# Reordering of the per-head-pair pipeline: next pair's K projection ahead of the current pair's closing stage, with renumbered PSUM ring fills and semaphore waits

A Trainium2 kernel in raw Bass, reviewed for correctness before it was run.

## The reference

~~~python
import numpy as np
import jax
import jax.numpy as jnp
def _softmax(x, axis=-1):
    return jax.nn.softmax(x, axis=axis)
def _gelu(x):
    return jax.nn.gelu(x, approximate=True)
def _silu(x):
    return jax.nn.silu(x)
def _sigmoid(x):
    return jax.nn.sigmoid(x)
def _layernorm(x, axis=-1, eps=1e-05):
    m = jnp.mean(x, axis=axis, keepdims=True)
    v = jnp.var(x, axis=axis, keepdims=True)
    return (x - m) / jnp.sqrt(v + eps)
def _scatter_add(tgt, idx, src, axis=0):
    return tgt.at[idx].add(src)
def _segment_sum(src, seg, n):
    return jax.ops.segment_sum(src, seg, n)
kernel_name = 'mk_adaln_d1_jaxref_r8_953152'
def setup_inputs(seed: int=0):
    np.random.seed(seed)
    _w = jnp.asarray
    def _L0_attn_setup():
        import jax, jax.numpy as jnp
        import numpy as np
        B, T, HID = (2, 256, 256)
        NKH, NVH = (16, 32)
        DK, DV = (128, 128)
        R = NVH // NKH
        KDIM, VDIM = (NKH * DK, NVH * DV)
        CONV_K = 4
        EPS = 1e-06
        def _silu(x):
            return x * jax.nn.sigmoid(x)
        def _l2norm(x, eps=1e-06):
            return x * jax.lax.rsqrt(jnp.sum(x * x, axis=-1, keepdims=True) + eps)
        key = jax.random.key(seed)
        ks = jax.random.split(key, 8)
        w = lambda k, shape, sc=0.02: jax.random.normal(k, shape, jnp.float32) * sc
        return {'hidden_states': jax.random.normal(ks[0], (B, T, HID), jnp.float32), 'W_qkvz': w(ks[1], (HID, 2 * KDIM + 2 * VDIM)), 'W_ba': w(ks[2], (HID, 2 * NVH)), 'conv_w': w(ks[3], (2 * KDIM + VDIM, CONV_K), 0.1), 'dt_bias': jnp.ones((NVH,), jnp.float32), 'A_log': jax.random.normal(ks[4], (NVH,), jnp.float32), 'norm_weight': jnp.ones((DV,), jnp.float32), 'W_out': w(ks[5], (VDIM, HID))}
    _L0_attn_in = _L0_attn_setup()
    def _L0_ffn_setup():
        import jax, jax.numpy as jnp
        import numpy as np
        TOP_K = 4
        key = jax.random.key(seed)
        ks = jax.random.split(key, 8)
        B, S, D, E, H, HS = (2, 256, 256, 16, 128, 512)
        scaled = lambda k, shape, fan: jax.random.normal(k, shape, jnp.float32) * fan ** (-0.5)
        return {'x': jax.random.normal(ks[0], (B, S, D), jnp.float32), 'w_router': scaled(ks[1], (D, E), D), 'we1': scaled(ks[2], (E, D, H), D), 'we3': scaled(ks[3], (E, D, H), D), 'we2': scaled(ks[4], (E, H, D), H), 'ws1': scaled(ks[5], (D, HS), D), 'ws3': scaled(ks[6], (D, HS), D), 'ws2': scaled(ks[7], (HS, D), HS)}
    _L0_ffn_in = _L0_ffn_setup()
    _L0_c = _w((lambda *s: np.random.randn(*s).astype(np.float32) * 0.05)(1, 256))
    _L0_wmod = _w((lambda *s: np.random.randn(*s).astype(np.float32) * 0.05)(256, 6 * 256) * 256 ** (-0.5))
    _d = {'L0_attn_hidden_states': _L0_attn_in['hidden_states'], 'L0_attn_W_qkvz': _L0_attn_in['W_qkvz'], 'L0_attn_W_ba': _L0_attn_in['W_ba'], 'L0_attn_conv_w': _L0_attn_in['conv_w'], 'L0_attn_dt_bias': _L0_attn_in['dt_bias'], 'L0_attn_A_log': _L0_attn_in['A_log'], 'L0_attn_norm_weight': _L0_attn_in['norm_weight'], 'L0_attn_W_out': _L0_attn_in['W_out'], 'L0_ffn_w_router': _L0_ffn_in['w_router'], 'L0_ffn_we1': _L0_ffn_in['we1'], 'L0_ffn_we3': _L0_ffn_in['we3'], 'L0_ffn_we2': _L0_ffn_in['we2'], 'L0_ffn_ws1': _L0_ffn_in['ws1'], 'L0_ffn_ws3': _L0_ffn_in['ws3'], 'L0_ffn_ws2': _L0_ffn_in['ws2'], 'L0_c': _L0_c, 'L0_wmod': _L0_wmod}
    _x0 = _d['L0_attn_hidden_states']
    _d['L0_attn_hidden_states'] = jax.random.normal(jax.random.fold_in(jax.random.key(seed), 1), (1, 1024, 256), dtype=_x0.dtype)
    del _x0
    return _d
def reference(L0_attn_hidden_states, L0_attn_W_qkvz, L0_attn_W_ba, L0_attn_conv_w, L0_attn_dt_bias, L0_attn_A_log, L0_attn_norm_weight, L0_attn_W_out, L0_ffn_w_router, L0_ffn_we1, L0_ffn_we3, L0_ffn_we2, L0_ffn_ws1, L0_ffn_ws3, L0_ffn_ws2, L0_c, L0_wmod):
    def _L0_attn_ref(hidden_states, W_qkvz, W_ba, conv_w, dt_bias, A_log, norm_weight, W_out):
        import jax, jax.numpy as jnp
        import numpy as np
        B, T, HID = (2, 256, 256)
        NKH, NVH = (16, 32)
        DK, DV = (128, 128)
        R = NVH // NKH
        KDIM, VDIM = (NKH * DK, NVH * DV)
        CONV_K = 4
        EPS = 1e-06
        def _silu(x):
            return x * jax.nn.sigmoid(x)
        def _l2norm(x, eps=1e-06):
            return x * jax.lax.rsqrt(jnp.sum(x * x, axis=-1, keepdims=True) + eps)
        Bv, Tv = hidden_states.shape[:2]
        qkvz = hidden_states @ W_qkvz
        ba = hidden_states @ W_ba
        qkvz = qkvz.reshape(Bv, Tv, NKH, 2 * DK + 2 * R * DV)
        q, k, v, z = jnp.split(qkvz, [DK, 2 * DK, 2 * DK + R * DV], axis=3)
        v = v.reshape(Bv, Tv, NVH, DV)
        z = z.reshape(Bv, Tv, NVH, DV)
        ba = ba.reshape(Bv, Tv, NKH, 2 * R)
        b, a = jnp.split(ba, 2, axis=3)
        b = b.reshape(Bv, Tv, NVH)
        a = a.reshape(Bv, Tv, NVH)
        mixed = jnp.concatenate([q.reshape(Bv, Tv, KDIM), k.reshape(Bv, Tv, KDIM), v.reshape(Bv, Tv, VDIM)], axis=-1)
        xp = jnp.pad(mixed, ((0, 0), (CONV_K - 1, 0), (0, 0)))
        conv = sum((xp[:, j:j + Tv, :] * conv_w[:, j] for j in range(CONV_K)))
        conv = _silu(conv)
        q, k, v = jnp.split(conv, [KDIM, 2 * KDIM], axis=-1)
        q = q.reshape(Bv, Tv, NKH, DK)
        k = k.reshape(Bv, Tv, NKH, DK)
        v = v.reshape(Bv, Tv, NVH, DV)
        beta = jax.nn.sigmoid(b)
        g = -jnp.exp(A_log) * jax.nn.softplus(a + dt_bias)
        alpha = jnp.exp(g)
        q = jnp.repeat(q, R, axis=2)
        k = jnp.repeat(k, R, axis=2)
        q = _l2norm(q) * DK ** (-0.5)
        k = _l2norm(k)
        def step(S, inp):
            q_t, k_t, v_t, a_t, b_t = inp
            S = S * a_t[..., None, None]
            err = jnp.einsum('bhkv,bhk->bhv', S, k_t)
            v_new = (v_t - err) * b_t[..., None]
            S = S + k_t[..., None] * v_new[..., None, :]
            o = jnp.einsum('bhkv,bhk->bhv', S, q_t)
            return (S, o)
        tm = lambda x: jnp.swapaxes(x, 0, 1)
        S0 = jnp.zeros((Bv, NVH, DK, DV), hidden_states.dtype)
        _, o = jax.lax.scan(step, S0, (tm(q), tm(k), tm(v), tm(alpha), tm(beta)))
        o = jnp.swapaxes(o, 0, 1)
        og = o * _silu(z)
        og = og * jax.lax.rsqrt(jnp.mean(og * og, axis=-1, keepdims=True) + EPS) * norm_weight
        return og.reshape(Bv, Tv, VDIM) @ W_out
    def _L0_ffn_ref(x, w_router, we1, we3, we2, ws1, ws3, ws2):
        import jax, jax.numpy as jnp
        import numpy as np
        TOP_K = 4
        B, S, D = x.shape
        T = B * S
        E = w_router.shape[1]
        xt = x.reshape(T, D)
        probs = jax.nn.softmax(xt @ w_router, axis=-1)
        top_w, top_i = jax.lax.top_k(probs, TOP_K)
        top_w = top_w / jnp.sum(top_w, axis=-1, keepdims=True)
        cw = jnp.zeros((T, E), xt.dtype).at[jnp.arange(T)[:, None], top_i].add(top_w)
        g = jax.nn.silu(jnp.einsum('td,edh->teh', xt, we1)) * jnp.einsum('td,edh->teh', xt, we3)
        g = g * cw[:, :, None]
        moe_out = jnp.einsum('teh,ehd->td', g, we2)
        shared = jax.nn.silu(xt @ ws1) * (xt @ ws3) @ ws2
        k = TOP_K
        out = shared / (k + 1) + moe_out * (k / (k + 1))
        return out.reshape(B, S, D)
    x = L0_attn_hidden_states
    mod = (_silu(L0_c) @ L0_wmod).reshape(L0_c.shape[0], 6, 1, -1)
    sa, ca, ga, sb, cb, gb = (mod[:, 0], mod[:, 1], mod[:, 2], mod[:, 3], mod[:, 4], mod[:, 5])
    ga = (2 * (ga >= 0) - 1) * jnp.maximum(jnp.abs(ga), 0.25)
    gb = (2 * (gb >= 0) - 1) * jnp.maximum(jnp.abs(gb), 0.25)
    h = _layernorm(x, axis=-1) * (1 + ca) + sa
    x = x + ga * _L0_attn_ref(h, L0_attn_W_qkvz, L0_attn_W_ba, L0_attn_conv_w, L0_attn_dt_bias, L0_attn_A_log, L0_attn_norm_weight, L0_attn_W_out)
    h = _layernorm(x, axis=-1) * (1 + cb) + sb
    x = x + gb * _L0_ffn_ref(h, L0_ffn_w_router, L0_ffn_we1, L0_ffn_we3, L0_ffn_we2, L0_ffn_ws1, L0_ffn_ws3, L0_ffn_ws2)
    return x
_drawn_inputs = setup_inputs
def setup_inputs(seed=0):
    import zlib
    import numpy as np
    out = dict(_drawn_inputs(seed))
    spreads = {'L0_attn_dt_bias': (1.0, 0.6), 'L0_attn_norm_weight': (1.0, 0.6)}
    factors = {'L0_attn_W_qkvz': 6.731,
     'L0_attn_W_ba': 8.0,
     'L0_attn_conv_w': 6.639,
     'L0_attn_A_log': 8.0,
     'L0_attn_W_out': 6.786,
     'L0_ffn_w_router': 13.09,
     'L0_ffn_ws1': 5.772,
     'L0_ffn_ws3': 5.485,
     'L0_ffn_ws2': 5.493,
     'L0_ffn_we1': 4.691,
     'L0_ffn_we3': 4.378,
     'L0_ffn_we2': 4.399}
    for name, (base, spread) in spreads.items():
        noise = np.random.default_rng([zlib.crc32(name.encode()), seed]).standard_normal(out[name].shape)
        drawn = base * np.exp(spread * noise) if base else spread * noise
        out[name] = jnp.asarray(drawn.astype(out[name].dtype))
    for name, factor in factors.items():
        out[name] = (out[name] * factor).astype(out[name].dtype)
    return out
~~~

## The kernel before

This version passed the check below.

Parts that the change does not touch are left out, as marked.

~~~python
import numpy as np
import concourse.bass as bass
from concourse import mybir
from contextlib import ExitStack
F32 = mybir.dt.float32
ALU = mybir.AluOpType
ACT = mybir.ActivationFunctionType
AX = mybir.AxisListType
T, D = 1024, 256
C = 128
NC = T // C
KT = D // 128
NP = 16
NH = 2 * NP
PW = 768
QCOL, KCOL, VCOL, ZCOL = 0, 128, 256, 512
NE, NS, TOPK = 16, 4, 4
HB = 64
BB = 16
LEVELS = 2
UG = 8
NU = 2 * NC
FILLS = 42
RING = 4
NT = NE + NS
MFILLS = 8
F_PROJ, F_NK, F_KK, F_NQ, F_V1, F_Z, F_KT, F_X1, F_LEVEL = 0, 6, 7, 11, 12, 14, 18, 20, 22
F_LAST = F_LEVEL + 6 * LEVELS
F_VT = F_LAST + 2
BASE_YIELDS = (1, 3, 5, 7, 8, 9, 10, 11, 12, 13, 14)
C_ID, C_ID64, C_MASK = 0, 128, 192
C_ONE = C_MASK + HB * LEVELS
C_ID16 = C_ONE + 1
C_BASE = C_ID16 + BB
C_PLACE = C_BASE + 2 * BB
C_N = C_PLACE + HB
def turns(k):
    return 1 if k < BB // 2 - 1 else 2
class Count:
    def __init__(self, sem, per):
# ... lines 41 to 43 left out
def adaln_block(nc, x, w_qkvz, w_ba, conv_w, dt_bias, a_log, norm_w, w_out, w_router, we1, we3, we2,
                ws1, ws3, ws2, c_in, wmod, consts, d_alpha, d_last, out):
    ctx = ExitStack()
    with ctx:
        def sb(name, shape):
            return ctx.enter_context(nc.sbuf_tensor(name, shape, F32))
        def sem(name):
            return ctx.enter_context(nc.semaphore(name))
# ... lines 52 to 93 left out
        bank = [ctx.enter_context(nc.psum_tensor(f"bank{i}", [128, 512], F32)) for i in range(8)]
        KSB, XRB, QSB, OGB = bank[4], bank[5], bank[6], bank[7]
# ... lines 96 to 107 left out
        steps = {}
        def link(eng, name, ins):
            steps[name] = steps.get(name, 0) + 1
            ins.then_inc(flag(name), 1)
            eng.wait_ge(flag(name), steps[name])
        def hold(eng, name):
            eng.sem_inc(flag(name), 1)
        w_in = [counted(f"w_loaded{i}", 16) for i in range(2)]
# ... lines 116 to 146 left out
        f_step = counted("scale_steps", 3 * NC)
        w13_in = [counted(f"w13_loaded{i}", 32) for i in range(2)]
        w2_in = [counted(f"w2_loaded{i}", 16) for i in range(2)]
        mfull = counted("moe_bank_filled", MFILLS)
        sg_ready = counted("silu_gate_ready", 2)
        g_ready = counted("hidden_ready", 2)
        cwe_ready = counted("weights_ready", 1)
        down_done = counted("down_added", NC)
        def drained(f):
            if f < F_NK:
                return x_copied, f - F_PROJ + 1
            if f == F_NK:
                return nk_ready, 1
            if f < F_NQ:
                return am_ready, f - F_KK + 1
            if f == F_NQ:
                return nk_ready, 2
            if f < F_Z:
                return x_copied, 6 + f - F_V1 + 1
            if f < F_KT:
                return z_ready, f - F_Z + 1
            if f < F_X1:
                return km_done, f - F_KT + 1
            if f < F_LEVEL:
                return x1_copied, f - F_X1 + 1
            if f < F_LAST:
                return inv, 1 + f - F_LEVEL + 1
            if f < F_VT:
                return last_copied, f - F_LAST + 1
            if f < F_VT + 4:
                return vp_done, f - F_VT + 1
            return last_copied, 2 + f - F_VT - 4 + 1
        def ring(f, par):
            return bank[(f + FILLS * par) % RING]
        def projection(t, q):
            return F_PROJ + 2 * t + q if t < 3 else F_V1 + q
        def pairs(eng, early, front, scan):
            def whole(part):
                for _ in part:
                    pass
            def both(n, before, m, par, after):
                def parts():
                    yield from front(n, m, par)
                    if after is not None:
                        yield from early(n + 1, after, 1 - par)
                work = parts()
                scan(before, 1 - par, lambda: next(work, None))
                whole(work)
            whole(early(0, 0, 0))
            whole(front(0, 0, 0))
            whole(early(1, 0, 1))
            with eng.Fori(0, NP // 2 - 1) as i:
                both(i * 2 + 1, i * 2, i, 1, i + 1)
                both(i * 2 + 2, i * 2 + 1, i + 1, 0, i + 1)
            both(NP - 1, NP - 2, NP // 2 - 1, 1, None)
            scan(NP - 1, 1, lambda: None)
        w_v = w_qkvz.rearrange("(k p) m -> p k m", p=128)
        wo_v = w_out.rearrange("(h p) m -> p h m", p=128)
        cw_v = conv_w.rearrange("(t p) j -> p t j", p=128)
        x_v = x.rearrange("b (c p) d -> p (b c) d", p=128)
# ... lines 207 to 225 left out
        WP = NE + TOPK
# ... lines 227 to 239 left out
        BAB, MODB, GATEB = bank[4], bank[5], bank[6]
        block = ctx.enter_context(nc.Block())
        @block.sync
        def _(sp):
# ... lines 244 to 251 left out
            def weights(n, par):
                m = n if isinstance(n, int) else None
                if m is None:
                    sp.wait_ge(full.sem, full.at(n, F_KT - 2 * FILLS))
                    hold(sp, "sp_held")
                sp.dma_start(wq[par][:, :, :], w_v[:, :, bass.ds(n * PW, PW)]).then_inc(w_in[par].sem, 16)
                if m is None:
                    sp.wait_ge(conv_done.sem, conv_done.at(n, -4))
                    hold(sp, "sp_held")
                sp.dma_start(cw[par][:, 0:1, :], cw_v[:, bass.ds(n + NP, 1), :]).then_inc(cw_in[par].sem, 16)
                sp.dma_start(cw[par][:, 1:2, :], cw_v[:, bass.ds(n, 1), :]).then_inc(cw_in[par].sem, 16)
                sp.dma_start(cw[par][:, 2:4, :], cw_v[:, bass.ds(n * 2 + 2 * NP, 2), :]).then_inc(
                    cw_in[par].sem, 16)
                if m is None:
# ... lines 266 to 287 left out
            with sp.Fori(1, NP // 2) as i:
                for par in range(2):
                    weights(i * 2 + par, par)
            sp.wait_ge(acc_done.sem, acc_done.at(NP, 0))
            sp.dma_start(xs, x_v).then_inc(flag("x_loaded"), 16)
            sp.dma_start(wr_sb, w_router.rearrange("(k p) m -> p k m", p=128)).then_inc(flag("wr_loaded"), 16)
# ... lines 294 to 320 left out
        PE = nc.tensor
        @block.tensor
        def _(pe):
# ... lines 324 to 360 left out
                last = PE.transpose(bank[4 + c // 4][0:NH, 128 * (c % 4):128 * (c % 4 + 1)],
                                    tmp[3][:, NH * c:NH * (c + 1)], ident)
            last.then_inc(flag("alpha_turned"), 1)
            pe.wait_ge(flag("products_ready"), 1)
            for c in range(NC):
                last = PE.transpose(bank[6][:, NH * c:NH * (c + 1)], eT[:, c, :], ident[0:NH, 0:NH])
            last.then_inc(flag("products_turned"), 1)
            pe.wait_ge(flag("tables_ready"), 1)
            def fill(n, par, f):
                ev, k = drained(f - RING) if f >= RING else (last_copied, 0)
                if ev is not inv:
                    pe.wait_ge(ev.sem, ev.at(n, k))
                return ring(f, par)
            def project(n, par, t, q):
                col = (KCOL, QCOL, VCOL, VCOL + 128)[t]
                b = fill(n, par, projection(t, q))
                for k in range(KT):
                    last = PE.matmul(b[:, :], wq[par][:, k, col:col + 128], hT[:, k, 512 * q:512 * (q + 1)],
                                     start=(k == 0), stop=(k == KT - 1))
                    if k < KT - 1 and t == 3:
                        yield
                last.then_inc(full.sem, 1)
            def project_z(n, par, j):
                b = fill(n, par, F_Z + j)
                for c in (2 * j, 2 * j + 1):
                    for k in range(KT):
                        last = PE.matmul(b[:, D * (c % 2):D * (c % 2 + 1)], hT[:, k, C * c:C * (c + 1)],
                                         wq[par][:, k, ZCOL:ZCOL + D], start=(k == 0), stop=(k == KT - 1))
                    if c % 2 == 0:
                        yield
                last.then_inc(full.sem, 1)
            def norms(n, par, w):
                b = fill(n, par, (F_NK, F_NQ)[w])
                pe.wait_ge(sq_ready.sem, sq_ready.at(n, w + 1))
                for c in range(NC):
                    last = PE.matmul(b[:, c:c + 1], vT[:, w, C * c:C * (c + 1)], ones, start=True, stop=True)
                last.then_inc(full.sem, 1)
            def products(n, par, j):
                pe.wait_ge(silu_done.sem, silu_done.at(n, 2))
                b = fill(n, par, F_KK + j)
                for c in (2 * j, 2 * j + 1):
                    last = PE.matmul(b[:, 256 * (c % 2):256 * (c % 2 + 1)], kq[par][:, c, 0, :],
                                     kq[par][:, c, :, :].rearrange("p a b -> p (a b)"), start=True, stop=True)
                last.then_inc(full.sem, 1)
            def early(n, m, par):
                pe.wait_ge(w_in[par].sem, w_in[par].at(m, 16))
                for t, q in ((0, 0), (0, 1), (1, 0), (1, 1), (2, 0), (2, 1)):
                    yield from project(n, par, t, q)
                    if (t, q) in ((0, 1), (1, 0), (2, 1)):
                        yield
                norms(n, par, 0)
                products(n, par, 0)
                products(n, par, 1)
            def front(n, m, par):
                products(n, par, 2)
                products(n, par, 3)
                yield
                norms(n, par, 1)
                yield
                yield from project(n, par, 3, 0)
                yield
                yield
                for _ in project(n, par, 3, 1):
                    pass
                yield
                for _ in project_z(n, par, 0):
# ... lines 427 to 431 left out
                for j in range(2):
                    b = fill(n, par, F_KT + j)
                    for c in range(4):
                        last = PE.transpose(b[:, 128 * c:128 * (c + 1)], kq[par][:, 4 * j + c, 0, :], ident)
                    last.then_inc(full.sem, 1)
                    yield
                yield
                yield
                yield from invert(n, par)
            def blocks(b, g, lhs, rhs):
                hold(pe, "pe_held")
                for i in range(UG):
                    u = UG * g + i
                    for lo in (0, HB):
                        last = PE.matmul(b[lo:lo + HB, HB * i:HB * (i + 1)], lhs(u, lo), rhs(u, lo),
                                         start=True, stop=True)
                last.then_inc(full.sem, 1)
            def invert(n, par):
                def a_of(u, lo):
                    return am[par][lo:lo + HB, u, 0, lo:lo + HB]
                def of(t):
                    return lambda u, lo: t[lo:lo + HB, u, :]
                pe.wait_ge(inv.sem, inv.at(n, 1))
                for g in range(2):
                    b = fill(n, par, F_X1 + g)
                    blocks(b, g, of(xt), lambda u, lo: cst[lo:lo + HB, C_ID64:C_ID64 + HB])
                yield
                for lvl in range(LEVELS):
                    f0, done = F_LEVEL + 6 * lvl, 1 + 6 * lvl
                    for g in range(2):
                        b = fill(n, par, f0 + g)
                        if lvl == 0:
                            pe.wait_ge(x1_copied.sem, x1_copied.at(n, g + 1))
                        else:
                            pe.wait_ge(inv.sem, inv.at(n, done - 6 + (4, 6)[g]))
                        blocks(b, g, a_of, of(xc))
                    yield
                    for g in range(2):
                        pe.wait_ge(inv.sem, inv.at(n, done + 1 + g))
                        b = fill(n, par, f0 + 2 + 2 * g)
                        blocks(b, g, of(yc), of(xt))
                        b = fill(n, par, f0 + 3 + 2 * g)
                        blocks(b, g, of(xt), of(yc))
                        yield
                for g in range(2):
                    b = fill(n, par, F_LAST + g)
                    pe.wait_ge(inv.sem, inv.at(n, 1 + 6 * LEVELS - 6 + (4, 6)[g]))
                    hold(pe, "pe_held")
                    for i in range(UG):
                        u = UG * g + i
                        last = PE.matmul(b[HB:C, HB * i:HB * (i + 1)], am[par][0:HB, u, 0, HB:C], xc[0:HB, u, :],
                                         start=True, stop=True)
                    last.then_inc(full.sem, 1)
                yield
                pe.wait_ge(silu_done.sem, silu_done.at(n, 4))
                for j in range(4):
                    b = fill(n, par, F_VT + j)
                    for i in range(4):
                        c, h = 2 * j + i // 2, i % 2
                        last = PE.transpose(b[:, 128 * i:128 * (i + 1)], vT[:, h, C * c:C * (c + 1)], ident)
                    last.then_inc(full.sem, 1)
                for g in range(2):
                    b = fill(n, par, F_VT + 4 + g)
                    pe.wait_ge(last_copied.sem, last_copied.at(n, g + 1))
                    hold(pe, "pe_held")
                    for i in range(UG):
                        u = UG * g + i
                        last = PE.matmul(b[0:HB, HB * i:HB * (i + 1)], yc[HB:C, u, :], xf[par][HB:C, u, HB:C],
                                         start=True, stop=True)
                    last.then_inc(full.sem, 1)
                yield
            def turn_out(n, c):
# ... lines 504 to 508 left out
            def project_out(n, par, c):
# ... lines 510 to 513 left out
                last.then_inc(wo_full.sem, 1)
            def scan(n, par, between):
                state = st[:, :, :].rearrange("p a b -> p (a b)")
                pe.wait_ge(km_done.sem, km_done.at(n, 2))
                pe.wait_ge(vp_done.sem, vp_done.at(n, 4))
                pe.wait_ge(last_copied.sem, last_copied.at(n, 4))
                for c in range(NC):
                    if c:
# ... lines 522 to 546 left out
                    if c:
                        pe.wait_ge(qse_ready.sem, qse_ready.at(n, c))
                    else:
                        pe.wait_ge(o1_ready.sem, o1_ready.at(n, 0))
                    for h in range(2):
# ... lines 552 to 554 left out
                    if c >= 2:
                        turn_out(n, c - 2)
                    between()
                for c in range(NC - 3, NC):
                    project_out(n, par, c)
                    if c < NC - 1:
                        between()
                        turn_out(n, c + 1)
                        between()
            pairs(pe, early, front, scan)
            pe.wait_ge(flag("rows_normed1"), NC)
            transposed_rows(1, xs)
            pe.wait_ge(flag("hT_ready1"), 4)
            pe.wait_ge(flag("wr_loaded"), 16)
            for c in range(NC):
                for k in range(KT):
                    last = PE.matmul(bank[4][:, NE * c:NE * (c + 1)], hT[:, k, C * c:C * (c + 1)], wr_sb[:, k, :],
                                     start=(k == 0), stop=(k == KT - 1))
            last.then_inc(flag("logits_full"), 1)
# ... lines 574 to 596 left out
        def _(act):
# ... lines 598 to 617 left out
            def copy_projection(n, par, t, q):
                if q == 0:
                    act.wait_ge(conv_done.sem, conv_done.at(n, max(t - 1, 0)))
                act.wait_ge(full.sem, full.at(n, projection(t, q) + 1))
                b = ring(projection(t, q), par)[:, :]
                nc.scalar.activation(xpad[t % 2][:, 3 + 512 * q:3 + 512 * (q + 1)], b, ACT.Copy)
                nc.scalar.activation(cacc[t % 2][:, 512 * q:512 * (q + 1)], b, ACT.Copy,
                                     scale=cw[par][:, t, 3:4]).then_inc(x_copied.sem, 1)
            def silu(n, par, t):
                act.wait_ge(conv_done.sem, conv_done.at(n, t + 1))
# ... lines 628 to 635 left out
            def scale_keys(n, par, j, h):
                act.wait_ge(wl_ready.sem, wl_ready.at(n, 1))
                act.wait_ge(full.sem, full.at(n, F_KT + j + 1))
                for i in range(4):
                    c = 4 * j + i
# ... lines 641 to 649 left out
                    last = nc.scalar.activation(
                        yc[lo:hi, :, 0:2 * BB].rearrange("p (h c) i -> p h c i", h=2)[:, :, 4 * q:4 * q + 4, :],
                        am[par][lo:hi, :, 0, lo:hi].rearrange("p (h c) i -> p h c i", h=2)[:, :, 4 * q:4 * q + 4, :],
                        ACT.Copy)
                last.then_inc(nb_ready.sem, 1)
            def silu_z(n, par, j):
                act.wait_ge(full.sem, full.at(n, F_Z + j + 1))
                nc.scalar.activation(sz[par][:, 2 * j:2 * j + 2, :].rearrange("p a b -> p (a b)"),
                                     ring(F_Z + j, par)[:, :], ACT.Silu).then_inc(z_ready.sem, 1)
            def early(n, m, par):
                act.wait_ge(cw_in[par].sem, cw_in[par].at(m, 48))
                copy_projection(n, par, 0, 0)
                copy_projection(n, par, 0, 1)
                yield
                copy_projection(n, par, 1, 0)
                yield
                copy_projection(n, par, 1, 1)
                silu(n, par, 0)
                square(n, par, 0)
                copy_projection(n, par, 2, 0)
                yield
                silu(n, par, 1)
                copy_projection(n, par, 2, 1)
            def front(n, m, par):
                square(n, par, 1)
                yield
                yield
                gather_blocks(n, par, 0)
                yield
                copy_projection(n, par, 3, 0)
# ... lines 680 to 698 left out
                for g in range(2):
                    act.wait_ge(full.sem, full.at(n, F_X1 + g + 1))
                    nc.scalar.activation(xc[:, UG * g:UG * (g + 1), :].rearrange("p a b -> p (a b)"),
                                         ring(F_X1 + g, par)[:, :], ACT.Copy).then_inc(x1_copied.sem, 1)
                yield
                yield
                yield
                silu(n, par, 2)
                yield
                yield
                yield
                silu(n, par, 3)
                yield
                for g in range(2):
                    act.wait_ge(full.sem, full.at(n, F_LAST + g + 1))
                    nc.scalar.activation(yc[HB:C, UG * g:UG * (g + 1), :].rearrange("p a b -> p (a b)"),
                                         ring(F_LAST + g, par)[HB:C, :], ACT.Copy, scale=-1.0).then_inc(
                                             last_copied.sem, 1)
                yield
                act.wait_ge(rs_ready.sem, rs_ready.at(n, 2))
                for j in range(4):
                    act.wait_ge(full.sem, full.at(n, F_VT + j + 1))
                    for i in range(2):
                        c = 2 * j + i
                        last = nc.scalar.activation(
                            vp[par][:, c, :, :].rearrange("p a b -> p (a b)"),
                            ring(F_VT + j, par)[:, 256 * i:256 * (i + 1)], ACT.Copy, scale=nk[par][:, 3, c:c + 1])
                    last.then_inc(vp_done.sem, 1)
                for g in range(2):
                    act.wait_ge(full.sem, full.at(n, F_VT + 4 + g + 1))
                    nc.scalar.activation(
                        xf[par][0:HB, UG * g:UG * (g + 1), HB:C],
                        ring(F_VT + 4 + g, par)[0:HB, :].rearrange("p (u c) -> p u c", u=UG),
                        ACT.Copy).then_inc(last_copied.sem, 1)
                yield
            def copy_out(n, c):
# ... lines 735 to 737 left out
            def square_sums(n, par, c):
                act.wait_ge(o2_ready.sem, o2_ready.at(n, c + 1))
                act.wait_ge(ss_ready.sem, ss_ready.at(n, 2 * c))
                for h in range(2):
                    nc.scalar.activation(junk[:, h, :], o2[c % 2][:, h, :], ACT.Square, scale=nk[par][:, 4, c:c + 1],
                                         accum_out=ss[:, c % 2, 0, h:h + 1]).then_inc(ss_ready.sem, 1)
            def scan(n, par, between):
                for c in range(NC):
                    if c:
# ... lines 747 to 761 left out
                between()
                square_sums(n, par, NC - 1)
                copy_out(n, NC - 2)
                between()
                between()
                copy_out(n, NC - 1)
                between()
            act.wait_ge(flag("tables_ready"), 1)
            nc.scalar.activation(sm[:, 4:6], sm[:, 2:4], ACT.Silu)
            pairs(act, early, front, scan)
            to_hT(1)
            act.wait_ge(flag("logits_shifted"), 1)
            nc.scalar.activation(pv[:, :, 0:NE], lg, ACT.Exp).then_inc(flag("exp_logits"), 1)
            with act.Fori(0, NT // 2) as i:
                for par in range(2):
                    e = i * 2 + par
                    for q in range(2):
                        act.wait_ge(mfull.sem, mfull.at(e, 2 * q + 1))
                        act.wait_ge(g_ready.sem, g_ready.at(e, 0))
                        nc.scalar.activation(sg[q], bank[2 * q][:, :], ACT.Silu).then_inc(sg_ready.sem, 1)
        V = nc.vector
        @block.vector
        def _(dve):
# ... lines 785 to 877 left out
            for r in range(2):
                V.tensor_scalar(table(0)[:, :, r, :], eb[:, :, r, :], -1.0, None, ALU.mult)
            dve.wait_ge(flag("last_spread"), 16)
            V.tensor_copy(table(1), lastb.rearrange("p (g r c) -> p g r c", g=NP, r=2)).then_inc(
                flag("tables_ready"), 1)
            dve.wait_ge(flag("tables_ready"), 1)
            dve.wait_ge(flag("consts_loaded"), 16)
            def add_tap(n, par, t, j):
                if j == 0:
                    dve.wait_ge(x_copied.sem, x_copied.at(n, 2 * t + 2))
                else:
                    dve.wait_ge(tap.sem, tap.at(n, 2 * t + j))
                a = cacc[t % 2][:, :]
                V.scalar_tensor_tensor(out=a, in0=xpad[t % 2][:, j:j + T], scalar=cw[par][:, t, j:j + 1], in1=a,
                                       op0=ALU.mult, op1=ALU.add).then_inc((tap if j < 2 else conv_done).sem, 1)
            def early(n, m, par):
                V.tensor_copy(sc[par][:, :, :, :].rearrange("p k r c -> p (k r c)"),
                              tab[:, bass.ds(n, 1), :, :, :].rearrange("p g k r c -> p (g k r c)")).then_inc(
                                  sc_ready.sem, 1)
                dve.wait_ge(al_in.sem, al_in.at(n, 16))
                for u in range(NU):
                    last = V.tensor_tensor_scan(lt[:, u, :], lt[:, u, :], ident, 0.0, ALU.mult, ALU.add)
                last.then_inc(lt_ready.sem, 1)
                yield
                add_tap(n, par, 0, 0)
                yield
                add_tap(n, par, 0, 1)
                add_tap(n, par, 0, 2)
                yield
                for j in range(3):
                    add_tap(n, par, 1, j)
                dve.wait_ge(full.sem, full.at(n, F_NK + 1))
                V.tensor_scalar(nk[par][:, 0, :], ring(F_NK, par)[:, 0:NC], 1e-6, None, ALU.add).then_inc(
                    nk_ready.sem, 1)
                dve.wait_ge(nk_ready.sem, nk_ready.at(n, 1))
                V.reciprocal(nk[par][:, 2, :], nk[par][:, 0, :]).then_inc(s_ready.sem, 1)
                dve.wait_ge(s_ready.sem, s_ready.at(n, 1))
# ... lines 915 to 920 left out
                V.tensor_tensor(wl[:, :, :], sj[:, :, :],
                                lt[:, :, C - 1].rearrange("p (h c) -> p h c", h=2), ALU.mult).then_inc(wl_ready.sem, 1)
            def front(n, m, par):
                for j in range(4):
                    dve.wait_ge(full.sem, full.at(n, F_KK + j + 1))
                    for i in range(4):
                        c, h = 2 * j + i // 2, i % 2
# ... lines 928 to 935 left out
                    if j == 1:
                        dve.wait_ge(full.sem, full.at(n, F_NQ + 1))
                        V.tensor_scalar(nk[par][:, 1, :], ring(F_NQ, par)[:, 0:NC], 1e-6, float(C), ALU.add,
                                        ALU.mult).then_inc(nk_ready.sem, 1)
                    yield
                yield from invert(n, m, par)
            def invert(n, m, par):
# ... lines 943 to 976 left out
                V.tensor_tensor(xt[:, :, :].rearrange("p u (b c) -> p u b c", c=BB),
                                bc(z.unsqueeze(2), [128, NU, HB // BB, BB]),
                                bc(cst[:, C_PLACE:C_PLACE + HB].rearrange("p (b c) -> p b c", c=BB).unsqueeze(1),
                                   [128, NU, HB // BB, BB]), ALU.mult).then_inc(inv.sem, 1)
                yield
                add_tap(n, par, 2, 0)
                add_tap(n, par, 2, 1)
                yield
                for lvl in range(LEVELS):
# ... lines 986 to 988 left out
                    for g in range(2):
                        dve.wait_ge(full.sem, full.at(n, f0 + g + 1))
                        V.tensor_tensor(yc[:, UG * g:UG * (g + 1), :], filled(g), mask(0, 128, lvl, UG),
                                        ALU.mult).then_inc(inv.sem, 1)
                    add_tap(n, par, *((2, 2), (3, 1))[lvl])
                    yield
                    for g in range(2):
                        us = slice(UG * g, UG * (g + 1))
                        dve.wait_ge(full.sem, full.at(n, f0 + 4 + 2 * g))
                        if lvl < LEVELS - 1:
                            last = V.tensor_tensor(xt[:, us, :], filled(2 + 2 * g), xt[:, us, :], ALU.add)
                        else:
                            for lo in (0, HB):
                                last = V.tensor_tensor(xf[par][lo:lo + HB, us, lo:lo + HB],
                                                       filled(2 + 2 * g)[lo:lo + HB], xt[lo:lo + HB, us, :], ALU.add)
                        last.then_inc(inv.sem, 1)
                        V.tensor_tensor(xc[:, us, :], filled(3 + 2 * g), xc[:, us, :], ALU.add).then_inc(inv.sem, 1)
                        if g == 0:
                            add_tap(n, par, *((3, 0), (3, 2))[lvl])
                        yield
                yield
                yield
            def add_out(n, c):
                dve.wait_ge(wo_full.sem, wo_full.at(n, c + 1))
                V.tensor_tensor(acc[:, c, :], OGB[:, 256:512], acc[:, c, :], ALU.add).then_inc(acc_done.sem, 1)
            def scan(n, par, between):
                for c in range(NC):
                    if c:
                        dve.wait_ge(ks_full.sem, ks_full.at(n, c))
                        if c == 1:
                            dve.wait_ge(vp_done.sem, vp_done.at(n, 4))
# ... lines 1020 to 1042 left out
                    if c == 0:
                        last = V.tensor_copy(o1[0][:, :, :], pu)
                    else:
                        dve.wait_ge(qse_ready.sem, qse_ready.at(n, c))
                        last = V.tensor_tensor(o1[c % 2][:, :, :], pu, qse[:, :, :], ALU.subtract)
                    last.then_inc(o1_ready.sem, 1)
                    between()
                for c in range(NC - 3, NC):
                    add_out(n, c)
                    if c < NC - 1:
                        between()
                        between()
            dve.wait_ge(flag("acc_cleared"), 1)
            pairs(dve, early, front, scan)
            dve.wait_ge(flag("x_loaded"), 32)
            dve.wait_ge(acc_done.sem, acc_done.at(NP, 0))
            then(V.tensor_tensor(acc[:, :, :], acc[:, :, :], bc(gate[:, 0:1, :], [128, NC, D]), ALU.mult))
            then(V.tensor_tensor(acc[:, :, :], acc[:, :, :], xs, ALU.add))
            norm_rows(1, acc)
            dve.wait_ge(flag("logits_full"), 1)
            lb = bank[4][:, 0:NC * NE].rearrange("p (c e) -> p c e", c=NC)
            then(V.tensor_reduce(row, lb, AX.X, ALU.max))
            V.tensor_tensor(lg, lb, bc(row.unsqueeze(2), [128, NC, NE]), ALU.subtract).then_inc(
# ... lines 1066 to 1109 left out
        def _(pool):
            P = nc.gpsimd
            for r in rounds:
                pool.sem_inc(r.sem, 1)
            P.memset(acc[:, :, :], 0.0).then_inc(flag("acc_cleared"), 1)
            def rstds(part):
                pool.wait_ge(flag(f"variances{part}"), 1)
                link(pool, "pool_step", P.tensor_scalar(rstd, mv[:, :, 1], 1e-5, None, ALU.add))
                P.tensor_tensor(rstd, rstd, nhalf, ALU.pow).then_inc(flag(f"rstd{part}"), 1)
            pool.wait_ge(flag("exponents_ready"), 1)
            rstds(0)
            pool.wait_ge(flag("tables_ready"), 1)
            pool.wait_ge(flag("nw_loaded"), 16)
            def early(n, m, par):
                yield from ()
            def front(n, m, par):
                pool.wait_ge(wo_in[par].sem, wo_in[par].at(m, 16))
                hold(pool, "pool_held")
                P.tensor_scalar(wo[par][:, :, :], wo[par][:, :, :], nw[:, :], None, ALU.mult).then_inc(won_ready.sem, 1)
                yield
                pool.wait_ge(nk_ready.sem, nk_ready.at(n, 2))
                for w in range(2):
                    P.tensor_tensor(nk[par][:, 3 + w, :], nk[par][:, w, :], half[:, w, :],
                                    ALU.pow).then_inc(rs_ready.sem, 1)
            def scan(n, par, between):
                pool.wait_ge(z_ready.sem, z_ready.at(n, 4))
                pool.wait_ge(rs_ready.sem, rs_ready.at(n, 2))
                between()
                for c in range(NC):
                    pool.wait_ge(o1_ready.sem, o1_ready.at(n, c + 1))
                    pool.wait_ge(og_full.sem, og_full.at(n, max(c - 1, 0)))
                    P.tensor_tensor(o2[c % 2][:, :, :], o1[c % 2][:, :, :],
                                    sz[par][:, c, :].rearrange("p (a b) -> p a b", a=2), ALU.mult).then_inc(
# ... lines 1143 to 1145 left out
                    sq, t1, t2, t3 = (ss[:, c % 2, k, :] for k in range(4))
                    pool.wait_ge(ss_ready.sem, ss_ready.at(n, 2 * c + 2))
                    hold(pool, "pool_held")
                    P.tensor_scalar(t1, sq, 1.0 / C, 1e-6, ALU.mult, ALU.add).then_inc(f_step.sem, 1)
                    pool.wait_ge(f_step.sem, f_step.at(n, 3 * c + 1))
                    P.tensor_tensor(t2, t1, half[:, 1, 0:2], ALU.pow).then_inc(f_step.sem, 1)
                    pool.wait_ge(f_step.sem, f_step.at(n, 3 * c + 2))
                    hold(pool, "pool_held")
                    P.tensor_scalar(t3, t2, nk[par][:, 4, c:c + 1], None, ALU.mult).then_inc(f_step.sem, 1)
                    pool.wait_ge(f_step.sem, f_step.at(n, 3 * c + 3))
                    P.tensor_tensor(o2[c % 2][:, :, :], o2[c % 2][:, :, :], bc(t3.unsqueeze(2), [128, 2, C]),
                                    ALU.mult).then_inc(o3_ready.sem, 1)
                    if c == 0:
                        between()
            pairs(pool, early, front, scan)
            pool.wait_ge(acc_done.sem, acc_done.at(NP, 0))
            P.memset(acc2, 0.0).then_inc(flag("acc2_cleared"), 1)
            rstds(1)
_INS = ["L0_attn_hidden_states", "L0_attn_W_qkvz", "L0_attn_W_ba", "L0_attn_conv_w", "L0_attn_dt_bias",
        "L0_attn_A_log", "L0_attn_norm_weight", "L0_attn_W_out", "L0_ffn_w_router", "L0_ffn_we1", "L0_ffn_we3",
        "L0_ffn_we2", "L0_ffn_ws1", "L0_ffn_ws3", "L0_ffn_ws2", "L0_c", "L0_wmod"]
def constants():
    c = np.zeros((128, C_N), np.float32)
    c[:, C_ID:C_ID + 128] = np.eye(128)
    p, q = np.arange(128)[:, None] % HB, np.arange(HB)[None, :]
    c[:, C_ID64:C_ID64 + HB] = p == q
    for lvl in range(LEVELS):
        b = BB * 2 ** lvl
        c[:, C_MASK + HB * lvl:C_MASK + HB * (lvl + 1)] = -1.0 * ((p // (2 * b) == q // (2 * b)) & (p // b > q // b))
# ... lines 1175 to 1180 left out
def kernel(**inputs):
# ... lines 1182 to 1185 left out
    for name in _INS:
        a = np.ascontiguousarray(inputs[name])
        arrays[f"in_{name}"] = a
        args.append(nc.dram_tensor(f"in_{name}", a.shape, F32, kind="ExternalInput").ap())
    arrays["in_constants"] = constants()
    args.append(nc.dram_tensor("in_constants", (128, C_N), F32, kind="ExternalInput").ap())
    args.append(nc.dram_tensor("decays", (NH, NC, C), F32, kind="Internal").ap())
    args.append(nc.dram_tensor("last_decays", (NH, NC), F32, kind="Internal").ap())
    args.append(nc.dram_tensor("out_0", (1, T, D), F32, kind="ExternalOutput").ap())
# ... lines 1195 to 1198 left out
~~~

## The change

The work of each key head is split into `begin`, `early`, `front` and `finish`, so that the K projection of head n+1 is issued before the last inversion block and the value transposes of head n. ScalarE and VectorE can then start on the next head's convolution while TensorE closes the current one. The PSUM ring fills are renumbered to follow the new issue order, with `F_LAST = FILLS + 2` reaching past one head's 42 fills. The `fill` helper maps each ring predecessor to the head that owns it, and the slots missing at the first and last head are made up with `sem_inc` on `full`.

~~~diff
--- before.py
+++ after.py
@@ -23,11 +23,12 @@
 FILLS = 42
 RING = 4
 NT = NE + NS
 MFILLS = 8
-F_PROJ, F_NK, F_KK, F_NQ, F_V1, F_Z, F_KT, F_X1, F_LEVEL = 0, 6, 7, 11, 12, 14, 18, 20, 22
-F_LAST = F_LEVEL + 6 * LEVELS
+F_K, F_QV, F_NK, F_KK, F_NQ, F_V1, F_Z, F_KT, F_X1, F_LEVEL = 0, 10, 14, 15, 19, 20, 22, 26, 28, 30
+F_LAST = FILLS + 2
 F_VT = F_LAST + 2
+F_END = F_VT + 6
 BASE_YIELDS = (1, 3, 5, 7, 8, 9, 10, 11, 12, 13, 14)
 C_ID, C_ID64, C_MASK = 0, 128, 192
 C_ONE = C_MASK + HB * LEVELS
 C_ID16 = C_ONE + 1
@@ -152,10 +153,12 @@
         g_ready = counted("hidden_ready", 2)
         cwe_ready = counted("weights_ready", 1)
         down_done = counted("down_added", NC)
         def drained(f):
+            if f < F_K + 2:
+                return x_copied, f + 1
             if f < F_NK:
-                return x_copied, f - F_PROJ + 1
+                return x_copied, 2 + f - F_QV + 1
             if f == F_NK:
                 return nk_ready, 1
             if f < F_NQ:
                 return am_ready, f - F_KK + 1
@@ -178,24 +181,30 @@
             return last_copied, 2 + f - F_VT - 4 + 1
         def ring(f, par):
             return bank[(f + FILLS * par) % RING]
         def projection(t, q):
-            return F_PROJ + 2 * t + q if t < 3 else F_V1 + q
-        def pairs(eng, early, front, scan):
+            return (F_K, F_QV, F_QV + 2, F_V1)[t] + q
+        def pairs(eng, begin, early, front, finish, scan):
             def whole(part):
                 for _ in part:
                     pass
             def both(n, before, m, par, after):
                 def parts():
                     yield from front(n, m, par)
                     if after is not None:
-                        yield from early(n + 1, after, 1 - par)
+                        begin(n + 1, after, 1 - par)
+                    yield from finish(n, par)
+                    if after is not None:
+                        yield from early(n + 1, 1 - par)
                 work = parts()
                 scan(before, 1 - par, lambda: next(work, None))
                 whole(work)
-            whole(early(0, 0, 0))
+            begin(0, 0, 0)
+            whole(early(0, 0))
             whole(front(0, 0, 0))
-            whole(early(1, 0, 1))
+            begin(1, 0, 1)
+            whole(finish(0, 0))
+            whole(early(1, 1))
             with eng.Fori(0, NP // 2 - 1) as i:
                 both(i * 2 + 1, i * 2, i, 1, i + 1)
                 both(i * 2 + 2, i * 2 + 1, i + 1, 0, i + 1)
             both(NP - 1, NP - 2, NP // 2 - 1, 1, None)
@@ -366,11 +375,24 @@
                 last = PE.transpose(bank[6][:, NH * c:NH * (c + 1)], eT[:, c, :], ident[0:NH, 0:NH])
             last.then_inc(flag("products_turned"), 1)
             pe.wait_ge(flag("tables_ready"), 1)
             def fill(n, par, f):
-                ev, k = drained(f - RING) if f >= RING else (last_copied, 0)
-                if ev is not inv:
-                    pe.wait_ge(ev.sem, ev.at(n, k))
+                before, f0 = 0, f - RING
+                if f0 < F_K or F_K + 2 <= f0 < F_QV:
+                    before, f0 = -1, f0 + FILLS
+                elif FILLS <= f0 < F_LAST:
+                    before, f0 = 1, f0 - FILLS
+                first, last = isinstance(n, int) and n == 0, isinstance(n, int) and n == NP - 1
+                if before < 0 and first:
+                    ev, k, before = x_copied, f0 - F_VT - 4 + 1, 0
+                    if k < 1:
+                        return ring(f, par)
+                elif before > 0 and last:
+                    return ring(f, par)
+                else:
+                    ev, k = drained(f0)
+                if ev is not inv or before:
+                    pe.wait_ge(ev.sem, ev.at(n + before, k))
                 return ring(f, par)
             def project(n, par, t, q):
                 col = (KCOL, QCOL, VCOL, VCOL + 128)[t]
                 b = fill(n, par, projection(t, q))
@@ -401,13 +423,20 @@
                 for c in (2 * j, 2 * j + 1):
                     last = PE.matmul(b[:, 256 * (c % 2):256 * (c % 2 + 1)], kq[par][:, c, 0, :],
                                      kq[par][:, c, :, :].rearrange("p a b -> p (a b)"), start=True, stop=True)
                 last.then_inc(full.sem, 1)
-            def early(n, m, par):
+            def begin(n, m, par):
                 pe.wait_ge(w_in[par].sem, w_in[par].at(m, 16))
-                for t, q in ((0, 0), (0, 1), (1, 0), (1, 1), (2, 0), (2, 1)):
+                for q in range(2):
+                    for _ in project(n, par, 0, q):
+                        pass
+            def early(n, par):
+                if isinstance(n, int) and n == 0:
+                    pe.wait_ge(full.sem, full.at(0, 2))
+                    pe.sem_inc(full.sem, F_QV - 2)
+                for t, q in ((1, 0), (1, 1), (2, 0), (2, 1)):
                     yield from project(n, par, t, q)
-                    if (t, q) in ((0, 1), (1, 0), (2, 1)):
+                    if q:
                         yield
                 norms(n, par, 0)
                 products(n, par, 0)
                 products(n, par, 1)
@@ -472,11 +501,15 @@
                         blocks(b, g, of(yc), of(xt))
                         b = fill(n, par, f0 + 3 + 2 * g)
                         blocks(b, g, of(xt), of(yc))
                         yield
+            def finish(n, par):
+                if isinstance(n, int) and n == NP - 1:
+                    pe.wait_ge(full.sem, full.at(n, FILLS))
+                    pe.sem_inc(full.sem, F_LAST - FILLS)
                 for g in range(2):
                     b = fill(n, par, F_LAST + g)
-                    pe.wait_ge(inv.sem, inv.at(n, 1 + 6 * LEVELS - 6 + (4, 6)[g]))
+                    pe.wait_ge(inv.sem, inv.at(n, 1 + 6 * LEVELS - 6 + (5, 6)[g]))
                     hold(pe, "pe_held")
                     for i in range(UG):
                         u = UG * g + i
                         last = PE.matmul(b[HB:C, HB * i:HB * (i + 1)], am[par][0:HB, u, 0, HB:C], xc[0:HB, u, :],
@@ -560,9 +593,9 @@
                     if c < NC - 1:
                         between()
                         turn_out(n, c + 1)
                         between()
-            pairs(pe, early, front, scan)
+            pairs(pe, begin, early, front, finish, scan)
             pe.wait_ge(flag("rows_normed1"), NC)
             transposed_rows(1, xs)
             pe.wait_ge(flag("hT_ready1"), 4)
             pe.wait_ge(flag("wr_loaded"), 16)
@@ -655,20 +688,19 @@
             def silu_z(n, par, j):
                 act.wait_ge(full.sem, full.at(n, F_Z + j + 1))
                 nc.scalar.activation(sz[par][:, 2 * j:2 * j + 2, :].rearrange("p a b -> p (a b)"),
                                      ring(F_Z + j, par)[:, :], ACT.Silu).then_inc(z_ready.sem, 1)
-            def early(n, m, par):
+            def begin(n, m, par):
                 act.wait_ge(cw_in[par].sem, cw_in[par].at(m, 48))
                 copy_projection(n, par, 0, 0)
                 copy_projection(n, par, 0, 1)
-                yield
+            def early(n, par):
                 copy_projection(n, par, 1, 0)
-                yield
                 copy_projection(n, par, 1, 1)
                 silu(n, par, 0)
                 square(n, par, 0)
+                yield
                 copy_projection(n, par, 2, 0)
-                yield
                 silu(n, par, 1)
                 copy_projection(n, par, 2, 1)
             def front(n, m, par):
                 square(n, par, 1)
@@ -708,8 +740,9 @@
                 yield
                 yield
                 silu(n, par, 3)
                 yield
+            def finish(n, par):
                 for g in range(2):
                     act.wait_ge(full.sem, full.at(n, F_LAST + g + 1))
                     nc.scalar.activation(yc[HB:C, UG * g:UG * (g + 1), :].rearrange("p a b -> p (a b)"),
                                          ring(F_LAST + g, par)[HB:C, :], ACT.Copy, scale=-1.0).then_inc(
@@ -767,9 +800,9 @@
                 copy_out(n, NC - 1)
                 between()
             act.wait_ge(flag("tables_ready"), 1)
             nc.scalar.activation(sm[:, 4:6], sm[:, 2:4], ACT.Silu)
-            pairs(act, early, front, scan)
+            pairs(act, begin, early, front, finish, scan)
             to_hT(1)
             act.wait_ge(flag("logits_shifted"), 1)
             nc.scalar.activation(pv[:, :, 0:NE], lg, ACT.Exp).then_inc(flag("exp_logits"), 1)
             with act.Fori(0, NT // 2) as i:
@@ -889,21 +922,24 @@
                     dve.wait_ge(tap.sem, tap.at(n, 2 * t + j))
                 a = cacc[t % 2][:, :]
                 V.scalar_tensor_tensor(out=a, in0=xpad[t % 2][:, j:j + T], scalar=cw[par][:, t, j:j + 1], in1=a,
                                        op0=ALU.mult, op1=ALU.add).then_inc((tap if j < 2 else conv_done).sem, 1)
-            def early(n, m, par):
+            def begin(n, m, par):
+                pass
+            def finish(n, par):
+                yield from ()
+            def early(n, par):
                 V.tensor_copy(sc[par][:, :, :, :].rearrange("p k r c -> p (k r c)"),
                               tab[:, bass.ds(n, 1), :, :, :].rearrange("p g k r c -> p (g k r c)")).then_inc(
                                   sc_ready.sem, 1)
                 dve.wait_ge(al_in.sem, al_in.at(n, 16))
                 for u in range(NU):
                     last = V.tensor_tensor_scan(lt[:, u, :], lt[:, u, :], ident, 0.0, ALU.mult, ALU.add)
                 last.then_inc(lt_ready.sem, 1)
                 yield
-                add_tap(n, par, 0, 0)
-                yield
-                add_tap(n, par, 0, 1)
-                add_tap(n, par, 0, 2)
+                for j in range(3):
+                    add_tap(n, par, 0, j)
+                yield
                 yield
                 for j in range(3):
                     add_tap(n, par, 1, j)
                 dve.wait_ge(full.sem, full.at(n, F_NK + 1))
@@ -1005,10 +1041,8 @@
                         V.tensor_tensor(xc[:, us, :], filled(3 + 2 * g), xc[:, us, :], ALU.add).then_inc(inv.sem, 1)
                         if g == 0:
                             add_tap(n, par, *((3, 0), (3, 2))[lvl])
                         yield
-                yield
-                yield
             def add_out(n, c):
                 dve.wait_ge(wo_full.sem, wo_full.at(n, c + 1))
                 V.tensor_tensor(acc[:, c, :], OGB[:, 256:512], acc[:, c, :], ALU.add).then_inc(acc_done.sem, 1)
             def scan(n, par, between):
@@ -1052,9 +1086,9 @@
                     if c < NC - 1:
                         between()
                         between()
             dve.wait_ge(flag("acc_cleared"), 1)
-            pairs(dve, early, front, scan)
+            pairs(dve, begin, early, front, finish, scan)
             dve.wait_ge(flag("x_loaded"), 32)
             dve.wait_ge(acc_done.sem, acc_done.at(NP, 0))
             then(V.tensor_tensor(acc[:, :, :], acc[:, :, :], bc(gate[:, 0:1, :], [128, NC, D]), ALU.mult))
             then(V.tensor_tensor(acc[:, :, :], acc[:, :, :], xs, ALU.add))
@@ -1119,9 +1153,13 @@
             pool.wait_ge(flag("exponents_ready"), 1)
             rstds(0)
             pool.wait_ge(flag("tables_ready"), 1)
             pool.wait_ge(flag("nw_loaded"), 16)
-            def early(n, m, par):
+            def begin(n, m, par):
+                pass
+            def early(n, par):
+                yield from ()
+            def finish(n, par):
                 yield from ()
             def front(n, m, par):
                 pool.wait_ge(wo_in[par].sem, wo_in[par].at(m, 16))
                 hold(pool, "pool_held")
@@ -1156,9 +1194,9 @@
                     P.tensor_tensor(o2[c % 2][:, :, :], o2[c % 2][:, :, :], bc(t3.unsqueeze(2), [128, 2, C]),
                                     ALU.mult).then_inc(o3_ready.sem, 1)
                     if c == 0:
                         between()
-            pairs(pool, early, front, scan)
+            pairs(pool, begin, early, front, finish, scan)
             pool.wait_ge(acc_done.sem, acc_done.at(NP, 0))
             P.memset(acc2, 0.0).then_inc(flag("acc2_cleared"), 1)
             rstds(1)
 _INS = ["L0_attn_hidden_states", "L0_attn_W_qkvz", "L0_attn_W_ba", "L0_attn_conv_w", "L0_attn_dt_bias",
~~~

## The check

The check is the build for the chip, then a run in the instruction-level simulator with its race detector on. The run must end, and the outputs must be finite and agree with the reference within bounds. The ways it can end:

A. it passes
B. a data race: two accesses to the same memory (SBUF, PSUM or DRAM) that nothing orders, a PSUM bank conflict among them
C. a semaphore race: a wait that different increments can meet, or an increment or clear that is not ordered with a wait and can change what the wait sees
D. deadlock or hang: instructions wait on each other for ever, whether the build finds the cycle, the simulator stops, or the run times out
E. NaN or inf turns up in an output or on the way
F. wrong values: finite, but they differ from the reference by more than the check allows
G. a read of memory that was never written or still holds another tile's data, or an access out of bounds
H. the build refuses the kernel: no space, an operand or instruction that the hardware rules do not allow, or a check of the builder such as low-precision accumulation
I. the chip stops the program with an error

## The review, before the run

**Ring order and `full` counts.** For head n, TensorE issues K as 0–1, QV 10–13, NK 14, KK 15–18, NQ 19, V1 20–21, Z 22–25, KT 26–27, X1 28–29 and levels 30–41. Next come head n+1's K (42–43 in n's numbers), LAST 44–45, VT 46–49 and the closing pair 50–51. Fills 44–51 of n are exactly the gap 2–9 of n+1.
- Head 0 makes 2 fills, then `pe.sem_inc(full.sem, F_QV - 2)` adds 8, then 32 fills follow. The total is 42.
- Head 15 reaches 15·42+42, adds 2, and ScalarE's wait at `F_LAST + 1` = 45 is met by fill 44.
- Both raw increments follow a wait for the preceding matmul completions, so they cannot overtake one.

Bank numbers agree: 42 mod 4 is 2, and 44+42·par equals 2+42·(1−par) mod 4.

**Ring predecessors in `fill`.**
- 0, 1 → 38, 39 of n−1: `inv` 10, 11. The wait is emitted because `before` is −1.
- 10–13 → 48–51 of n−1: `vp_done` 3, 4 and `last_copied` 3, 4.
- 46, 47 → K of n+1: `x_copied` 1, 2.
- 48–51 → `last_copied` 1, 2 and `vp_done` 1, 2.
- 44, 45 → 40, 41: `inv` 12, 13. `fill` emits no wait here, but the changed `(5, 6)[g]` gives 12 and 13 before the matmuls. The old 4 would have given 11, too early for fill 44.
- Head 0: fills 0, 1, 10, 11 are the ring's first uses of banks 0–3 and need no wait. Fills 12, 13 wait for `x_copied` 1, 2.
- Head 15: fills 46, 47 really follow 38, 39, already covered by the waits for 12 and 13.

**SBUF reuse.**
- `xpad[0]`/`cacc[0]`: `begin` waits for `conv_done.at(n, 0)`, so all four channels of the previous head are done. ScalarE's `silu(n, par, 2)` is earlier in its own queue.
- `vT`: `square(n+1, 0)` stays behind `finish(n)`, where ScalarE waited for the transposes that read it.
- `yc`, `xc`: the next writers follow the closing `full` waits.
- `wq[par]`: the SP wait `F_KT - 2 * FILLS` still means that all Z fills of n−2 are done.
- `kq` of the scan's parity: `silu(n+1, 0)` moves earlier. It should still follow `square_sums(n, par, NC - 1)`, whose `o2_ready` wait covers the last chunk's reads.

**Least trusted place: the interleave with `scan`.** Each engine mixes two chains through `between()`, and part of that code is left out. VectorE's `sc[par]` copy has no wait and moves two turns earlier. It is safe only after the last chunk's `qse_ready` wait. The visible yields, with reasonable guesses for the hidden ones, put the last level at turn 24 on TensorE, ScalarE and VectorE. The chunk loop seems to hold 24 turns, with four more in the tail, so the copy lands at turn 25.

On the same count:

| Turn | TensorE | ScalarE | VectorE |
|---|---|---|---|
| 25 | K, LAST | K copies, LAST copies | `sc`, `lt` |
| 26 | VT, closing pair | `vp`, `xf` | taps 0 |
| 27 | Q | Q copies, `silu` 0 | – |
| 28 | V0 | V0 copies, `silu` 1 | taps 1, then waits for NK |
| 29 | NK, products | – | – |

VectorE waits at 28 for TensorE's 29, ahead of its own `add_out(7)`. TensorE passes `project_out(7)` first, which should need `add_out(6)` and `copy_out(7)`. Both come earlier on their engines, so there is no cycle. ScalarE's `silu(n, par, 1)` needs taps 1, which precede the NK wait. VectorE's earlier `al_in` wait is safe if SP issues that load before the `wo` load; this code is hidden.

**Shapes and generators.** Every `begin` is a plain function, and every `early` and `finish` is a generator, on all four engines. `m` is used only in `begin` and `front` in the visible code. `F_PROJ` has no visible use left, and `F_END` is unused. Arithmetic, masks and dtypes are untouched, so values should be identical.

A 77%, B 7%, C 3%, D 8%, E 1%, F 1%, G 1%, H 2%, I 0%.
Forecast: A

## The result

The version failed with a data race.

~~~text
RaceCondition: Single-core race (core 0)
WRITE(cacc0) without proper synchronization with prior op READ(cacc0) which is Activation instruction #61, but this WRITE is only synchronized with Activation instructions through #60.
Prior Instruction I-3161 : ACT Activation wait:S[conv_done]>=4 out=[dt.float32@vT_set:[[2048, 128], [1, 1024]]] in=[dt.float32@cacc0_set:[[1024, 128], [1, 1024]], 0, 1, 0] func=ActivationFunctionType.Silu  update:S[silu_done]++1
Current Instruction I-3168 : ACT Activation out=[dt.float32@cacc0_set:[[1024, 128], [1, 512]]] in=[dt.float32@bank2_set:[[512, 128], [1, 512]], 0, dt.float32@cw1_set+3:[[16, 128], [1, 1]], 0] func=ActivationFunctionType.Copy  update:S[projection_copied]++1
~~~

## The repair

A later version passed the same check. Against the failing version:

~~~diff
--- before.py
+++ after.py
@@ -645,18 +645,19 @@
             act.wait_ge(flag("gates_loaded"), 32)
             nc.scalar.activation(tmp[6][:, 0:NH], alg, ACT.Exp).then_inc(flag("exp_ready"), 1)
             act.wait_ge(flag("b_copied"), 1)
             nc.scalar.activation(tmp[7], tmp[5], ACT.Exp, scale=-1.0).then_inc(flag("exp_ready"), 1)
             act.wait_ge(flag("g_ready"), 1)
             nc.scalar.activation(tmp[3], tmp[4], ACT.Exp, scale=-1.0).then_inc(flag("alpha_ready"), 1)
             def copy_projection(n, par, t, q):
                 if q == 0:
                     act.wait_ge(conv_done.sem, conv_done.at(n, max(t - 1, 0)))
+                    act.wait_ge(silu_done.sem, silu_done.at(n, max(t - 1, 0)))
                 act.wait_ge(full.sem, full.at(n, projection(t, q) + 1))
                 b = ring(projection(t, q), par)[:, :]
                 nc.scalar.activation(xpad[t % 2][:, 3 + 512 * q:3 + 512 * (q + 1)], b, ACT.Copy)
                 nc.scalar.activation(cacc[t % 2][:, 512 * q:512 * (q + 1)], b, ACT.Copy,
                                      scale=cw[par][:, t, 3:4]).then_inc(x_copied.sem, 1)
             def silu(n, par, t):
                 act.wait_ge(conv_done.sem, conv_done.at(n, t + 1))
                 dst = kq[par][:, :, t, :] if t < 2 else vT[:, t - 2, :]
                 src = cacc[t % 2][:, :]
~~~

## Why

**The fault.** `cacc[0]` holds channels 0 and 2 of a head in turn, since `copy_projection` and `silu` both index `cacc[t % 2]`. Moving `begin(n + 1, ...)` ahead of `finish(n, par)` moves the next head's channel-0 write up towards this head's channel-2 read. The wait that used to cover that pair is now left behind the write.

**The two instructions.**
- The prior operation is a `Silu` that reads all 1024 columns of `cacc0` and writes the first half of `vT_set`. With `dst = kq[par][:, :, t, :] if t < 2 else vT[:, t - 2, :]`, that is `silu(n, par, 2)`.
- The current operation writes 512 columns of `cacc0` from offset 0, with its scale at `cw1_set+3`. That is `copy_projection(n, 1, 0, 0)`, the first call in ScalarE's `begin` for an odd head.
- Its source, `bank2`, agrees with `ring(0, 1)` = 42 mod 4 = 2.
- The printed `S[conv_done]>=4` fits head 0, where `silu` waits for `conv_done.at(n, t + 1)` with t = 2, if the count starts one high as `pool.sem_inc(r.sem, 1)` suggests. The write is then in `begin(1, 0, 1)`. The class `Count` and the list `rounds` are left out, so this trip is a fit and not a proof.

**What the write waits for.** In `begin`, ScalarE waits for `cw_in`, for `conv_done.at(n, 0)` and for the K fill.
- `conv_done` is raised by VectorE's taps. The last of them, channel 3 in level 1, follows level matmuls that waited for `x1_copied`.
- The K fill follows `inv` 10 or 11, also from VectorE.

So these waits prove that ScalarE's own `x1_copied` copies are complete. In `front`, those two copies come directly before `silu(n, par, 2)`. This matches "only synchronized with Activation instructions through #60", with the silu as #61. No visible wait in the chain depends on `silu_done` for channel 2: TensorE's `products` waits only for count 2.

**Why the earlier version passed.** There, `early(n + 1)` came after the whole of `front(n)`. TensorE waits for `silu_done.at(n, 4)` before the value transposes, and ScalarE waits for their `full` counts before it fills `vp`. ScalarE thus learned through TensorE that its own silus were complete. Those lines now sit in `finish`, behind `begin`.

**The repair.** It adds one line: `act.wait_ge(silu_done.sem, silu_done.at(n, max(t - 1, 0)))`. For t = 0 this asks for all four silus of the previous head, so the reader of `cacc[0]` has completed. It stands under `if q == 0:`, and the q = 1 write follows it in the same queue, so both halves are covered. The wait cannot lock up, because those silus are earlier in ScalarE's queue.

This cures the missing order rather than hiding the report, since it waits for the completion of the actual reader. For t = 0 it asks for one silu more than the buffer needs.

The t = 1 case is already covered by `finish`, which precedes `early`. For t = 2 and 3 the line names the previous readers, channels 0 and 1. `square`, whose body is left out, probably covered them already. The repair changes no other line.

**Not settled.** The exact instruction count behind #60 and #61 cannot be rebuilt from the code shown.

## On a chip

Probably only the checker objects, though no chip run is shown. The Trainium skill's page "ScalarE: Activation LUTs" puts the overlap of back-to-back ACTIVATEs at about 93 ns, while by its formula the 1024-column `silu(n, par, 3)` that stands between the read and the write takes about 1 µs. Applying that timing to a write behind a read is an inference, not a measurement.

## The review in hindsight

The step that failed is in the SBUF reuse list: "ScalarE's `silu(n, par, 2)` is earlier in its own queue." It took queue order as completion and closed `cacc[0]` on that. The preceding clause, on `conv_done.at(n, 0)`, covers VectorE's taps, which are not the last reader of `cacc[0]`; the silu is.

Visible code argued against the assumption. `square_sums` makes ScalarE wait for `ss_ready.at(n, 2 * c)`, a semaphore that ScalarE itself raises. GpSimd waits for its own `f_step` counts in the same way.

The review's next line held the right test: it cleared `vT` because `square(n+1, 0)` stays behind `finish(n)`, where ScalarE waits for TensorE. The same question put to `cacc[0]` shows `begin` ahead of that wait, and the diff shows the move. For head 0, TensorE's `silu_done.at(n, 4)` is the first visible wait that covers the third silu, and it too sits after `begin`.

The ring arithmetic and `full` counts were not contradicted: the repaired version leaves them as they were and passes. The least-trust mark went to the `scan` interleave, but the reported pair lies within ScalarE's `front` and `begin`. Case B was given 7%.

## What to carry to other kernels

When work is moved earlier on one engine, list every wait it used to stand behind, including waits that only carried news of that engine's own completions by way of another engine. For each reused buffer, find the last reader on each engine and a wait or an explicit drain that proves it complete; for compute on ScalarE, VectorE or GpSimd, an earlier place in the same queue is not such a proof for the race detector. The convolution's semaphore did not stand for the silu that read its result afterwards.
